# A change to a kernel

A Trainium2 kernel in raw Bass. Each change is traced through the code before it is run; then its result is given, and at the end why.

## The inputs

From the reference program:

~~~python
kernel_name = 'mk_gnn_resnorm_d4_gnn_r8_1d0580'
~~~

The reference program's inputs, by name, type and shape:

~~~text
x: float32 [6250, 64]
src: int32 [206250]
dst: int32 [206250]
edge_attr_16: float32 [206250, 16]
edge_attr_32: float32 [206250, 32]
L0_gnn_W1: float32 [160, 64]
L0_gnn_b1: float32 [64]
L0_gnn_W2: float32 [64, 64]
L0_gnn_b2: float32 [64]
L1_gnn_W_l: float32 [64, 64]
L1_gnn_b_l: float32 [64]
L1_gnn_W_r: float32 [64, 64]
L1_gnn_b_r: float32 [64]
L1_gnn_W_e: float32 [16, 64]
L1_gnn_att: float32 [4, 16]
L1_gnn_bias: float32 [64]
L1_gnn_gamma: float32 [64]
L1_gnn_beta: float32 [64]
L2_gnn_W: float32 [64, 64]
L2_gnn_a: float32 [128]
~~~

## The kernel

This version passes the check below. Parts that the changes do not touch are left out, as marked.

~~~python
import numpy as np
import concourse.bass as bass
from concourse import mybir
from contextlib import ExitStack
F32 = mybir.dt.float32
BF16 = mybir.dt.bfloat16
I32 = mybir.dt.int32
ALU = mybir.AluOpType
ACT = mybir.ActivationFunctionType
AX = mybir.AxisListType.X
P = 128
N = 6250
E = 206250
D = 64
HEADS = 4
B = 7
Q = 4
GQ = 8
U = 8
NB = -(-E // (P * B))
NT = NB * B
# ... lines 22 to 29 left out
HI = -(-(N + 1) // P)
# ... lines 31 to 35 left out
LAST_C = -(-NB // P)
# ... lines 37 to 44 left out
KEYS = 2 * HI
# ... lines 46 to 48 left out
BUILD = {"mlp": (36, NB, 9, 0), "gatv2": (0, NB, 5, 1755), "gat": (0, 216, 9, 2910)}
NSP = 2910 + 216 * 9
assert all(BUILD[a][3] + (BUILD[a][1] - BUILD[a][0]) * BUILD[a][2] == BUILD[b][3]
           for a, b in (("mlp", "gatv2"), ("gatv2", "gat"))) and NSP >= NS
# ... lines 53 to 57 left out
class Layer:
    def __init__(self, index, name, gathered, window, attr, heads, gather_table, window_table):
        self.index = index
        self.name, self.gathered, self.window, self.attr, self.heads = name, gathered, window, attr, heads
# ... lines 62 to 64 left out
        self.parts = 3 if window == D else 1
        self.win_dt = BF16 if self.parts == 3 else F32
def in_slot(slot):
    return 16 * sum(min(B, ETILES - n * B) for n in range(slot, NB, GQ))
class Batch:
    def __init__(self, loop, c):
        self.loop, self.c = loop, c
        self.q = c % Q
        self.n = loop * U + c
        self.turn = loop * (U // Q) + c // Q
        self.gq = c % GQ
        self.gturn = loop * (U // GQ) + c // GQ
    def __add__(self, d):
        return Batch(self.loop, self.c + d)
    def exists(self):
        return not isinstance(self.n, int) or 0 <= self.n < NB
    def used(self, back=0):
        return self.n + 1 - back
    def landed(self, dmas=1):
        return (self.turn + 1) * (16 * dmas)
    def tiles(self):
        return min(B, ETILES - self.n * B) if isinstance(self.n, int) else B
# ... lines 87 to 90 left out
def wait(eng, sem, count):
    if not isinstance(count, int) or count > 0:
        eng.wait_ge(sem, count)
def over_batches(first, step, eng, start):
    loops = (NB - start) // U - 1
    for n in range(first, start):
        step(Batch(0, n))
# ... lines 98 to 104 stand in the diff
def load_windows(nc, eng, L, S, win, win_in, b, tiles):
    _, bases = nc.values_load_multi_w_load_instructions(
        S["base_row"][0:1, bass.ds(b.n * B + tiles[0], len(tiles))], engines=[eng.engine], min_val=0, max_val=N,
        skip_runtime_bounds_check_because="they are destinations, which lie in 0..N")
    for j, base in zip(tiles, bases):
        eng.dma_start(win[:, b.q, j, :], L.window_table[bass.ds(base, P), :]).then_inc(win_in[b.q], 16)
def edge_pass(nc, L, S, hist):
# ... lines 112 to 117 stand in the diff
        def sb(name, shape, dt=F32):
            return ctx.enter_context(nc.sbuf_tensor(f"{L.name}_{name}", shape, dt))
        def pb(name, shape):
            return ctx.enter_context(nc.psum_tensor(f"{L.name}_{name}", shape, F32))
        def sem(name):
            return ctx.enter_context(nc.semaphore(f"{L.name}_{name}"))
# ... lines 124 to 130 left out
        sums = [pb(f"sums{n}", [P, 512]) for n in range(2)]
        in_psum = pb("in_psum", [P, 2 * 512])
        consts, att_of = in_psum[:, 0:CONSTS // 2].bitcast(BF16), in_psum[:, 2 * 512 - D:2 * 512]
        rel_of, iota_of, lane_of = (consts[:, o:o + w] for o, w in ((0, NT), (NTP, P), (NTP + P, 1)))
        if L.window:
            hot = sb("hot", [P, Q, B, P], L.win_dt)
            win = sb("win", [P, Q, B, L.parts * L.window], L.win_dt)
            z = [pb(f"z{n}", [P, 512]) for n in range(2)]
            zs = sb("zs", [P, Q, B * L.window])
            act_out = sb("act_out", [P, Q, B * L.window])
        if ax:
            attrT = sb("attrT", [P, Q, len(groups), P])
        if soft:
            logits = sb("logits", [P, Q, B * H]) if H > 1 else act_out
            edges = sb("edges", [B * H, Q, 2, P])
            segmax = sb("segmax", [B * H, Q, P])
            diff = sb("diff", [P, Q, B * H])
            msg = sb("msg", [P, Q, B, L.msg])
            turned_ps = pb("turned_ps", [P, 512])
            lt_ps = turned_ps[0:B * H, 0:P]
            mb_all = turned_ps[:, P:P + 2 * P]
            mb_ps = mb_all[:, 0:B * H]
            mb_cols = B * H + B * H % 2
        if hist:
            hot_hi = sb("hot_hi", [P, 2, B, HI], BF16)
            hot_lo = sb("hot_lo", [P, 2, B, P], BF16)
            count_ps = pb("count_ps", [P, 512])
            step_rows = sb("step_rows", [P, HALF, ROW_W], BF16)
# ... lines 159 to 165 left out
                "p (b e) -> p b e", e=P)
            mixed = S["masks"][:, :, :, :].rearrange("p r a e -> p (r a e)").bitcast(BF16)[:, 0:HALF * P].rearrange(
                "p (b e) -> p b e", e=P)
        build_from, build_end, per_batch, first_step = BUILD[L.name]
        build_groups = [(k, min(GROUP, per_batch - k)) for k in range(0, per_batch, GROUP)]
        build_ps = pb("build_ps", [P, 512])
        hot_src = sb("hot_src", [P, 2, per_batch, P], BF16)
        hot_key = sb("hot_key", [P, 2, per_batch, KEYS], BF16)
        block_out = sb("block_out", [P, 2, per_batch * KEYS], BF16)
        gathered = [S[f"gathered{q}"] for q in range(GQ)]
        rel_in = [sem(f"rel_in{q}") for q in range(Q)]
# ... lines 177 to 183 left out
        act_done = sem("act_done")
        if L.window:
            win_in = [sem(f"win_in{q}") for q in range(Q)]
            hot_made = sem("hot_made")
            z_made = sem("z_made")
        if ax:
            attr_in = [sem(f"attr_in{q}") for q in range(Q)]
        if soft:
# ... lines 192 to 195 left out
            logits_turned = sem("logits_turned")
            prefix_done = sem("prefix_done")
            max_ready = sem("max_ready")
            max_turned = sem("max_turned")
            diff_ready = sem("diff_ready")
            weights_ready = sem("weights_ready")
# ... lines 202 to 204 left out
        blocks_copied = sem("blocks_copied")
# ... lines 206 to 213 left out
        lg_ready = (logits_ready if H > 1 else act_done) if soft else None
        block = ctx.enter_context(nc.Block())
        start = 40 if hist else GQ
        def builds(b):
            return not isinstance(b.n, int) or build_from <= b.n < build_end
        def first_of(b):
            return b.loop * (U * per_batch) + ((b.c - build_from) * per_batch + first_step)
        def built(b, groups=0, back=0):
            return (b.n + (1 - build_from - back)) * len(build_groups) - (len(build_groups) - groups if groups else 0)
# ... lines 223 to 227 left out
        def _(sp):
            def step(i):
                b = i + 2
                if b.exists():
                    wait(sp, masks_made, b.used(Q))
# ... lines 233 to 235 left out
                    if L.window:
                        wait(sp, z_made, b.used(Q))
                        if ax:
                            sp.dma_start(attrT[0:ax * groups[0][1], b.q, :, :],
# ... lines 240 to 250 stand in the diff
                                 block_out[:, o.c % 2, :]).then_inc(blocks_out[o.c % 2], 16)
                if hist and isinstance(i.n, int) and i.n == 1:
# ... lines 253 to 255 left out
                if hist and isinstance(i.n, int) and i.n == 7:
# ... lines 257 to 260 left out
                if soft and b.exists():
                    wait(sp, max_ready, b.used(Q))
# ... lines 263 to 265 left out
                if isinstance(i.n, int):
                    later_writes(i.n)
            def later_writes(n):
# ... lines 269 to 274 left out
                fills = range(NB - 7, NB - 3) if hist else range(1, 9, 2)
# ... lines 276 to 281 left out
            for n in range(NB - Q, NB):
# ... lines 283 to 289 left out
        def _(pool):
            freed = {"mlp": z_added, "gatv2": None, "gat": None, "mean": sums_made}[L.name]
            freed = freed or msg_ready
            for n in range(NB):
                b = Batch(0, n)
                if hist and n in STEPS_AT:
# ... lines 296 to 300 left out
                    for j in range(m):
                        pool.indirect_dma_start(
                            out=step_rows[:, j, :], out_offset=None, in_=S["tile_rows"],
# ... lines 304 to 309 stand in the diff
                        out=G[:, b.gq, j * L.gathered:(j + 1) * L.gathered], out_offset=None, in_=L.gather_table,
                        in_offset=bass.IndirectOffsetOnAxis(ap=S["src_cols"][:, t:t + 1], axis=0)
                    ).then_inc(gathered[b.gq], 16)
        @block.vector
        def _(dve):
            def one_hots(b):
                wait(dve, rel_in[b.q], b.landed())
                wait(dve, z_made, b.used(Q))
                nc.vector.tensor_tensor(hot[:, b.q, :, :], relv[:, b.q, :, :],
                                        bc(lane_of, 2, [P, B, P]), ALU.is_equal).then_inc(hot_made, 1)
            def same_destination(b):
                wait(dve, rel_in[b.q], b.landed())
                wait(dve, sums_made, b.used(Q))
                nc.vector.tensor_tensor(same[:, b.q, :, :], relv[:, b.q, :, :],
                                        bc(rel_of[:, bass.ds(b.n * B, B)], 2, [P, B, P]),
                                        ALU.is_equal).then_inc(masks_made, 1)
            def add_gathered(b):
                wait(dve, gathered[b.gq], b.rows_landed(L.index))
                wait(dve, z_made, b.used())
                if not soft:
                    wait(dve, act_done, b.used(Q))
                w = L.window
                made = z[b.q % 2][:, 0:B * w]
                total = made if soft else zs[:, b.q, :]
# ... lines 334 to 336 left out
            def leaky(b):
                wait(dve, below_made, b.used())
                nc.vector.scalar_tensor_tensor(out=act_out[:, b.q, :], in0=zs[:, b.q, :], scalar=1.0 - SLOPE,
                                               in1=z[b.q % 2][:, 0:B * L.window], op0=ALU.mult, op1=ALU.add
                                               ).then_inc(act_done, 1)
            def prefix(b):
                wait(dve, logits_turned, b.used())
                wait(dve, edges_in[b.q], b.landed())
                nc.vector.tensor_tensor_scan(lt_ps, edges[:, b.q, 0, :], lt_ps, 0.0, ALU.add, ALU.max
                                             ).then_inc(prefix_done, 1)
                wait(dve, prefix_done, b.used())
                wait(dve, max_turned, b.used(Q))
                nc.vector.tensor_tensor_scan(segmax[:, b.q, ::-1], edges[:, b.q, 1, ::-1], lt_ps[:, ::-1],
                                             0.0, ALU.add, ALU.max).then_inc(max_ready, 1)
            def heads_dot(b):
                wait(dve, act_done, b.used())
# ... lines 353 to 355 left out
                wait(dve, att_done, b.used())
                nc.vector.tensor_reduce(logits[:, b.q, :],
                                        zs[:, b.q, :].rearrange("p (r c) -> p r c", c=D // H), AX, ALU.add
                                        ).then_inc(logits_ready, 1)
            def subtract_max(b):
                wait(dve, max_turned, b.used())
                wait(dve, weights_ready, b.used(Q))
                nc.vector.tensor_tensor(diff[:, b.q, :], logits[:, b.q, :], mb_ps, ALU.subtract
                                        ).then_inc(diff_ready, 1)
            def weigh(b):
                wait(dve, weights_ready, b.used())
                c = D // H
                nc.vector.tensor_tensor(
                    msg[:, b.q, :, 0:D].rearrange("p b (h c) -> p b h c", c=c),
                    Gv[:, b.gq, :, 0:D].rearrange("p b (h c) -> p b h c", c=c),
                    bc(msg[:, b.q, :, D:D + H], 3, [P, B, H, c]), ALU.mult).then_inc(msg_ready, 1)
            def count(b):
                wait(dve, hist_used, b.used(2))
# ... lines 374 to 376 left out
                                        bc(S["lo_cols"][:, bass.ds(b.n * B, B)], 2, [P, B, P]), ALU.is_equal
                                        ).then_inc(hist_ready, 1)
            def step(i):
                if L.window and (i + 1).exists():
                    one_hots(i + 1)
                if i.exists():
# ... lines 383 to 401 stand in the diff
                    count(i)
                if hist and isinstance(i.n, int):
                    step_work(i.n)
                if i.exists() and builds(i):
                    build_hots(i)
            def build_hots(b):
                if hist and isinstance(b.n, int) and b.n == build_from:
                    dve.wait_ge(cols_copied, 2 * (len(LO_TURNS) + len(KEY_TURNS)))
                wait(dve, blocks_made, built(b, back=2))
                cols = bass.ds(first_of(b), per_batch)
                nc.vector.tensor_tensor(hot_src[:, b.c % 2, :, :], bc(iota_of, 1, [P, per_batch, P]),
                                        bc(S["src_lo"][:, cols], 2, [P, per_batch, P]), ALU.is_equal)
                nc.vector.tensor_tensor(hot_key[:, b.c % 2, :, :], bc(iota_of[:, 0:KEYS], 1, [P, per_batch, KEYS]),
                                        bc(S["keys"][:, cols], 2, [P, per_batch, KEYS]), ALU.is_equal
                                        ).then_inc(hots_made, 1)
            chain = Chain(dve, chain_s) if hist else None
            def step_work(n):
# ... lines 419 to 427 left out
                if n == 5:
                    dve.wait_ge(step_turned, 1)
                    v.memset(step_carry[:, 0:1], 0.0)
                    chain(v.tensor_copy(step_carry[:, 1:SB + 1], build_ps[:, D:D + SB]))
                    chain(v.tensor_tensor_scan(step_carry[:, 1:SB + 1], step_carry[:, 1:SB + 1],
                                               step_carry[:, 1:SB + 1], 0.0, ALU.max, ALU.max))
                    chain(v.tensor_tensor(S["step_t"][:, :], build_ps[:, 0:SB], step_carry[:, 0:SB], ALU.max))
                    v.tensor_copy(step_idx[:, :], S["step_t"][:, :]).then_inc(step_found, 1)
                for h, (k, m) in enumerate(HALVES):
                    off, rho_h, mixed_h = step_off[:, k:k + m], rho[:, 0:m, :], mixed[:, 0:m, :]
                    if n == KEYS_AT[h]:
# ... lines 439 to 441 left out
                        chain(v.tensor_tensor(off, S["step_t"][:, k:k + m], S["step_no"][:, k:k + m], ALU.subtract))
# ... lines 443 to 449 left out
                    if n == KEYS_AT[h] + 2:
                        if h:
                            dve.wait_ge(turned_s, len(LO_TURNS) + len(KEY_TURNS))
                        chain(v.scalar_tensor_tensor(out=mixed_h, in0=rho_h, scalar=1.0, in1=rho_h,
                                                     op0=ALU.subtract, op1=ALU.mult))
# ... lines 455 to 461 left out
            if soft:
# ... lines 463 to 465 left out
            if hist:
                dve.wait_ge(hist_used, NB)
                nc.vector.tensor_copy(S["counts"][:, :], count_ps[0:HI, 0:P])
        @block.scalar
        def _(act):
            def copy_sums(b):
                wait(act, sums_made, b.used())
                wait(act, stored[b.q], b.landed_before())
                act.activation(outv[:, b.q, :, 0:L.msg],
                               sums[b.q % 2][:, 0:B * L.msg].rearrange("p (b w) -> p b w", b=B), ACT.Copy
                               ).then_inc(sums_copied, 1)
            def nonlinear(b):
                wait(act, z_added, b.used())
                if soft:
                    wait(act, logits_ready if H > 1 else act_done, b.used(Q))
                    act.activation(zs[:, b.q, :], z[b.q % 2][:, 0:B * L.window], ACT.Relu, scale=-1.0
                                   ).then_inc(below_made, 1)
                else:
                    wait(act, sums_made, b.used(Q))
                    act.activation(act_out[:, b.q, :], zs[:, b.q, :], ACT.Relu).then_inc(act_done, 1)
            def exponentiate(b):
                wait(act, diff_ready, b.used())
                wait(act, sums_made, b.used(Q))
                wait(act, stored[b.q], b.landed_before())
                act.activation(outv[:, b.q, :, L.msg:L.row],
                               mb_ps.rearrange("p (b h) -> p b h", h=H), ACT.Copy)
                act.activation(msg[:, b.q, :, D:D + H],
                               diff[:, b.q, :].rearrange("p (b h) -> p b h", h=H), ACT.Exp
                               ).then_inc(weights_ready, 1)
            def copy_block(b, g):
                k, m = build_groups[g]
                wait(act, blocks_made, built(b, g + 1))
                if g == 0:
                    wait(act, blocks_out[b.c % 2], (b.loop * (U // 2) + (b.c - build_from) // 2) * 16)
                act.activation(block_out[:, b.c % 2, k * KEYS:(k + m) * KEYS], build_ps[:, 0:m * KEYS], ACT.Copy
                               ).then_inc(blocks_copied, 1)
            def copy_cols(n):
                for h, (k, m) in enumerate(HALVES):
                    for to, turns in ((S["src_lo"], LO_TURNS), (S["keys"], KEY_TURNS)):
                        if n - TURN_AT[h] in turns:
# ... lines 506 to 508 left out
                            act.activation(to[:, (k + g) * P:(k + g + w) * P], build_ps[:, 0:w * D].bitcast(BF16),
                                           ACT.Copy).then_inc(cols_copied, 1)
# ... lines 511 to 521 stand in the diff
                    copy_cols(i.n)
                w = i + 2
# ... lines 524 to 531 stand in the diff
            ident = S["ident"]
            def make_z(b):
                wait(pe, hot_made, b.used())
                wait(pe, win_in[b.q], b.landed(B))
                wait(pe, act_done if soft else z_added, b.used(2))
                w = L.window
                if ax:
                    wait(pe, attr_in[b.q], b.landed())
                for t0, nt in groups or [(0, B)]:
                    if ax:
                        g = groups.index((t0, nt))
                        pe.matmul(z[b.q % 2][:, t0 * w:(t0 + nt) * w], attrT[0:nt * ax, b.q, g, :],
                                  S["attr_w"][ax][0:nt * ax, 0:nt * w], start=True, stop=True)
                    for j in range(t0, t0 + nt):
                        for part in range(L.parts):
                            last = pe.matmul(z[b.q % 2][:, j * w:(j + 1) * w], hot[:, b.q, j, :],
                                             win[:, b.q, j, part * w:(part + 1) * w],
                                             start=not ax and part == 0, stop=True, skip_group_check=True)
                last.then_inc(z_made, 1)
            def turn_max(b):
                wait(pe, max_ready, b.used())
                wait(pe, diff_ready, b.used(1))
                wait(pe, weights_ready, b.used(1))
                pe.matmul(mb_all[:, 0:mb_cols], segmax[:, b.q, :], ident[0:B * H, 0:mb_cols], start=True, stop=True
# ... lines 556 to 563 stand in the diff
                if soft:
                    wait(pe, msg_ready, b.used())
                elif L.window:
                    wait(pe, act_done, b.used())
                else:
                    wait(pe, gathered[b.gq], b.rows_landed(L.index))
                wait(pe, sums_copied, b.used(2))
                for j in range(B):
                    if soft:
                        rhs = msg[:, b.q, j, :]
                    elif L.window:
                        rhs = act_out[:, b.q, j * D:(j + 1) * D]
                    else:
                        rhs = Gv[:, b.gq, j, :]
                    last = pe.matmul(sums[b.q % 2][:, j * L.msg:(j + 1) * L.msg], same[:, b.q, j, :], rhs,
                                     start=True, stop=True)
                last.then_inc(sums_made, 1)
            def add_counts(b):
                wait(pe, hist_ready, b.used())
                for j in range(B):
                    first = isinstance(b.n, int) and b.n == 0 and j == 0
                    final = isinstance(b.n, int) and b.n == NB - 1 and j == B - 1
                    last = pe.matmul(count_ps[0:HI, 0:P], hot_hi[:, b.c % 2, j, :], hot_lo[:, b.c % 2, j, :],
                                     start=first, stop=final, skip_group_check=True)
                last.then_inc(hist_used, 1)
            def build_block(b, g):
                k, m = build_groups[g]
                wait(pe, hots_made, built(b) // len(build_groups) if isinstance(b.n, int)
                     else b.n + (1 - build_from))
                wait(pe, blocks_copied, built(b, g + 1) - 1)
                for j in range(m):
                    last = pe.matmul(build_ps[:, j * KEYS:(j + 1) * KEYS], hot_src[:, b.c % 2, k + j, :],
                                     hot_key[:, b.c % 2, k + j, :], start=True, stop=True)
                last.then_inc(blocks_made, 1)
            def turn_steps(n):
                if n == 4:
                    pe.wait_ge(step_scanned, 1)
                    pe.transpose(build_ps[:, 0:SB], step_run[:, :], ident[0:SB, 0:SB])
                    pe.matmul(build_ps[:, D:D + SB], step_last[:, :], ident[0:SB, 0:SB], start=True, stop=True
                              ).then_inc(step_turned, 1)
                for h, (k, m) in enumerate(HALVES):
                    for source, turns in ((step_rows, LO_TURNS), (mixed, KEY_TURNS)):
                        if n - TURN_AT[h] in turns:
# ... lines 607 to 612 left out
                            turned = build_ps[:, :].bitcast(BF16)
# ... lines 614 to 616 left out
                            last.then_inc(turned_s, 1)
            def step(i):
                p = i + (-1)
                if p.exists() and builds(p):
                    build_block(p, 0)
                if soft and p.exists():
                    turn_max(p)
                if L.window and (i + 1).exists():
# ... lines 625 to 632 stand in the diff
                    turn_steps(i.n)
                if p.exists() and builds(p) and len(build_groups) > 1:
# ... lines 635 to 647 left out
def prepare(nc, L, S, A):
    ctx = ExitStack()
    with ctx:
        def sb(name, shape, dt=F32):
            return ctx.enter_context(nc.sbuf_tensor("prep_" + name, shape, dt))
        def sem(name):
            return ctx.enter_context(nc.semaphore("prep_" + name))
# ... lines 655 to 777 left out
        def _(pool):
# ... lines 779 to 785 left out
            chain(pool.memset(S["ident"][:, :], 0.0))
            chain(pool.affine_select(out=S["ident"][:, :], in_=S["ident"][:, :], compare_op=ALU.not_equal, fill=1.0,
# ... lines 788 to 807 left out
        def _(dve):
# ... lines 809 to 812 left out
            v.tensor_tensor(f["rel"][:, :, :], f["dst"][:, :, :], f["dst"][:, :, 0:1].to_broadcast([P, RB, P]),
                            ALU.subtract).then_inc(rel_ready, 1)
            chain(v.tensor_scalar(hi_int[:, :, :], f["dst"][:, :, :], 1.0 / P, 127.0 / 256.0, ALU.mult,
                                  ALU.subtract))
# ... lines 817 to 822 left out
            v.tensor_copy(S["ident_bf"][:, :], S["ident"][:, :])
# ... lines 824 to 834 left out
            chain(v.tensor_scalar(tile_at[:, :], f["dst"][:, :, 0], 0.5, 0.25, ALU.mult, ALU.subtract))
# ... lines 836 to 841 left out
            chain(v.tensor_scalar(hi_int[:, :, :], f["src"][:, :, :], 1.0 / P, 127.0 / 256.0, ALU.mult, ALU.subtract))
# ... lines 843 to 852 left out
            v.tensor_scalar(both, both, 1.0, BIG, ALU.subtract, ALU.mult)
# ... lines 854 to 863 left out
            v.tensor_tensor(S["through"][:, :], last_a[:, :], last_b[:, :], ALU.is_equal)
        @block.scalar
        def _(act):
# ... lines 867 to 875 left out
            act.activation(f["src"][:, :, :], rows["src"][:, :, :], ACT.Copy).then_inc(src_made, 1)
            act.wait_ge(rel_ready, 1)
            act.activation(rel_bf[:, :, :], f["rel"][:, :, :], ACT.Copy).then_inc(rel_made, 1)
            tables(range(FIRST_CHUNKS))
            for n, (k, r) in enumerate(jobs[SRC_JOBS:]):
                m = min(SG, RB - r)
                act.wait_ge(turned_made, SRC_JOBS + n + 1)
                act.activation(cols[k][:, r * P:(r + m) * P], turned[n % 2][:, 0:m * P], ACT.Copy
# ... lines 884 to 889 left out
        def _(pe):
# ... lines 891 to 899 left out
            for n, (k, r) in enumerate(jobs):
# ... lines 901 to 903 left out
                for j in range(m):
                    last = pe.transpose(turned[n % 2][:, j * P:(j + 1) * P], f[k][:, r + j, :], S["ident"][:, :])
# ... lines 906 to 908 left out
            pe.transpose(scores_ps[0:D, 0:D], S["w3"][:, 0:D], S["ident"][0:D, 0:D]).then_inc(w3_turned, 1)
# ... lines 910 to 912 left out
class Rank:
    def __init__(self, nc, ctx, S):
        def sb(name, shape, dt=F32):
            return ctx.enter_context(nc.sbuf_tensor("rank_" + name, shape, dt))
        def sem(name):
            return ctx.enter_context(nc.semaphore("rank_" + name))
        self.nc, self.S = nc, S
        self.ones, self.upto, self.before = sb("ones", [HI, P]), sb("upto", [HI, P]), sb("before", [HI, 1])
        self.last, self.first, self.whole = sb("last", [P, HI]), sb("first", [P, HI]), sb("whole", [P, HI], I32)
# ... lines 922 to 924 left out
    def on_vector(self, dve, chain, ranked):
        v, S = self.nc.vector, self.S
# ... lines 927 to 934 left out
        chain(v.tensor_scalar(self.last[:, :], self.ps[:, 2 * P:2 * P + HI], 1.0, None, ALU.subtract))
        chain(v.tensor_tensor(self.first[:, :], self.last[:, :], S["degree"][:, :], ALU.subtract))
        chain(v.tensor_scalar(self.first[:, :], self.first[:, :], 1.0, None, ALU.add))
        for e, t in ((self.first, self.tile_f), (self.last, self.tile_l)):
            chain(v.tensor_scalar(self.whole[:, :], e[:, :], 1.0 / P, 127.0 / 256.0, ALU.mult, ALU.subtract))
            chain(v.tensor_copy(t[:, :], self.whole[:, :]))
        v.tensor_tensor(S["spans"][:, :], self.tile_l[:, :], self.tile_f[:, :], ALU.is_gt)
        chain(v.tensor_scalar(self.whole[:, :], self.tile_l[:, :], 1.0 / B, 3.0 / B, ALU.mult, ALU.subtract))
# ... lines 943 to 949 left out
    def on_tensor(self, pe):
        ps, S, upto = self.ps, self.S, self.upto
# ... lines 952 to 954 left out
        pe.transpose(ps[:, P:P + HI], S["counts"][:, :], S["ident"][0:HI, 0:HI])
        pe.transpose(ps[:, 2 * P:2 * P + HI], upto[:, :], S["ident"][0:HI, 0:HI]).then_inc(self.turned, 1)
class Projection:
    def __init__(self, nc, ctx, name, S, jobs):
        self.nc, self.S, self.jobs = nc, S, jobs
# ... lines 960 to 966 left out
    def on_tensor(self, pe, numbers):
        for n in numbers:
            _, k, m, source, _, _ = self.jobs[n]
            wait(pe, self.turned_copied, n - 1)
            for j in range(m):
                last = pe.transpose(self.turned[n % 2][:, j * P:(j + 1) * P], source[:, k + j, :],
                                    self.S["ident"][:, :])
# ... lines 974 to 982 left out
    def on_scalar(self, act, numbers):
        for n in numbers:
# ... lines 985 to 987 left out
            act.activation(self.lhsT[:, n % 2, 0:m * P], self.turned[n % 2][:, 0:m * P], ACT.Copy
# ... lines 989 to 1005 left out
class Tables:
    def __init__(self, nc, ctx, L, S, projection):
        self.nc, self.L, self.S, self.projection = nc, L, S, projection
# ... lines 1009 to 1013 left out
        if L.parts == 3:
            self.parts = ctx.enter_context(nc.sbuf_tensor(n + "_parts", [P, 2, CHUNK, 3 * L.window], BF16))
            self.rounded = ctx.enter_context(nc.semaphore(n + "_rounded"))
            self.left = ctx.enter_context(nc.semaphore(n + "_left"))
    def on_vector(self, dve, c):
        v, L, q = self.nc.vector, self.L, c % 2
# ... lines 1020 to 1029 left out
        if L.parts == 3:
            g, w = L.gathered, L.window
            left = self.table[:, q, 0:m0, g:g + w]
            for part in range(2):
                out = left if part == 0 else self.parts[:, q, 0:m0, 2 * w:3 * w]
                dve.wait_ge(self.rounded, 2 * c + part + 1)
                v.tensor_tensor(out, left, self.parts[:, q, 0:m0, part * w:(part + 1) * w], ALU.subtract
                                ).then_inc(self.left, 1)
    def on_scalar(self, act, c):
        L, q = self.L, c % 2
        if L.parts != 3:
            return
        m0, g, w = CHUNKS[c][1], L.gathered, L.window
        act.wait_ge(self.filled, c + 1)
        wait(act, self.stored[q], 16 * self.stores * (c // 2))
        for part in range(2):
            if part:
                act.wait_ge(self.left, 2 * c + 1)
            act.activation(self.parts[:, q, 0:m0, part * w:(part + 1) * w], self.table[:, q, 0:m0, g:g + w],
                           ACT.Copy).then_inc(self.rounded, 1)
    def store(self, eng, c):
        L, q = self.L, c % 2
        k0, m0 = CHUNKS[c]
        g, w = L.gathered, L.window
# ... lines 1054 to 1060 left out
        else:
            with self.nc.allow_non_contiguous_dma(reason="a column of the window table"):
# ... lines 1063 to 1071 left out
def dense(nc, L, S, nxt):
    soft = L.heads > 0
    H, M, K = L.heads, L.msg, KN
    T, C = S["T_" + L.name], S["C_" + L.name]
    ctx = ExitStack()
    with ctx:
        def sb(name, shape, dt=F32):
            return ctx.enter_context(nc.sbuf_tensor(f"{L.name}_d_{name}", shape, dt))
        def sem(name):
            return ctx.enter_context(nc.semaphore(f"{L.name}_d_{name}"))
# ... lines 1082 to 1090 left out
        if soft:
# ... lines 1092 to 1123 left out
        if L.name == "gat":
            neg = sb("neg", [P, K, D])
            elu_in, clipped, elu_out = sem("elu_in"), sem("clipped"), sem("elu_out")
        if nxt.window:
# ... lines 1128 to 1143 left out
        counts = [min(P, NB - c * P) for c in range(LAST_C)]
        Tv = T.rearrange("(n p b) w -> n p (b w)", p=P, b=B)
        turns = []
        for c in range(LAST_C):
            for j0 in range(0, B, SG):
                turns.append((tail_sums, tails, c, j0, min(SG, B - j0)))
                if soft:
                    turns.append((tail_max, wide, c, j0, min(SG, B - j0)))
        backs = [(s, r, min(SG, RB - r)) for r in range(0, RB, SG) for s in (("state", "top") if soft else ("state",))]
# ... lines 1153 to 1158 left out
        def _(sp):
            if not nxt.window:
# ... lines 1161 to 1183 left out
        def _(pool):
# ... lines 1185 to 1192 left out
            early = EARLY_SOFT if soft else EARLY
# ... lines 1194 to 1204 left out
        def _(pe):
# ... lines 1206 to 1208 left out
            if soft:
                pe.wait_ge(wide_made, 1)
            for n, (dst, src, c, j0, m) in enumerate(turns):
                wait(pe, copied, n - 1)
                k = counts[c]
                for j in range(m):
                    last = pe.transpose(ps[n % 2][0:M, j * P:j * P + k], src[0:k, c, j0 + j, 0:M],
                                        S["ident"][0:k, 0:k])
# ... lines 1217 to 1219 left out
            for n, (s, r, m) in enumerate(backs):
                wait(pe, back_copied, n - 1)
                src = state if s == "state" else top
                for j in range(m):
                    last = pe.transpose(ps[n % 2][:, j * P:j * P + M], src[:, (r + j) * P:(r + j + 1) * P],
                                        S["ident"][0:M, 0:M])
# ... lines 1226 to 1247 left out
        def _(act):
            for n, (dst, src, c, j0, m) in enumerate(turns):
# ... lines 1250 to 1252 left out
                act.activation(
                    dst[:, t0:t0 + k * B].rearrange("f (n b) -> f b n", b=B)[:, j0:j0 + m, :],
                    ps[n % 2][0:M, 0:m * P].rearrange("f (b n) -> f b n", b=m)[:, :, 0:k], ACT.Copy
                ).then_inc(copied, 1)
            if soft:
# ... lines 1258 to 1260 left out
            for n, (s, r, m) in enumerate(backs):
# ... lines 1262 to 1264 left out
                act.activation(rows[:, r:r + m, to],
                               ps[n % 2][:, 0:m * P].rearrange("p (r f) -> p r f", r=m)[:, :, part], ACT.Copy
# ... lines 1267 to 1282 left out
            for c in range(NCH + 2):
                if c < NCH and L.name == "gat":
# ... lines 1285 to 1305 left out
        def _(dve):
# ... lines 1307 to 1310 left out
            def scan_soft():
# ... lines 1312 to 1324 left out
                chain(v.tensor_scalar(gate[:, :], S["through"][0:M, :], 1.0, BIG, ALU.subtract, ALU.mult))
# ... lines 1326 to 1328 left out
                chain(v.tensor_tensor(tail_max[:, :], tail_max[:, :], fade[:, :], ALU.subtract))
                chain(v.tensor_tensor(gate[:, 1:NT], fade[:, 0:NT - 1], fade[:, 1:NT], ALU.subtract))
# ... lines 1331 to 1333 left out
                v.tensor_tensor(gate[:, 1:NT], fade[:, 1:NT], S["through"][0:M, 1:NT], ALU.mult)
# ... lines 1335 to 1340 left out
            def softmax_sums(g):
# ... lines 1342 to 1351 left out
                v.tensor_tensor(weight[:, 0, s, :], last_tile[:, :, M:L.row], up, ALU.subtract)
                v.tensor_tensor(weight[:, 1, s, :], carried_top[:, s, :], up, ALU.subtract).then_inc(shifted, 1)
# ... lines 1354 to 1367 left out
            def batch_norm():
# ... lines 1369 to 1377 left out
                for c in range(NCH):
                    s = span(c)
                    v.tensor_tensor(nodes[:, s, :], nodes[:, s, :], bc(mean[:, :], 1, [P, s.stop - s.start, D]),
                                    ALU.subtract).then_inc(bn_centred, 1)
# ... lines 1382 to 1393 left out
            def combine(c):
# ... lines 1395 to 1399 left out
                if not soft:
# ... lines 1401 to 1403 left out
                elif L.name == "gat":
# ... lines 1405 to 1435 left out
            if soft:
                v.tensor_scalar(unspanned[:, :], S["spans"][:, 0:K], 1.0, BIG, ALU.subtract, ALU.mult)
# ... lines 1438 to 1442 left out
                v.tensor_tensor_scan(state[:, 1:NT], S["through"][0:M, 0:NT - 1], tail_sums[:, 0:NT - 1], 0.0,
                                     ALU.mult, ALU.add).then_inc(scanned, 1)
# ... lines 1445 to 1469 left out
OLD_Q = 4
# ... lines 1471 to 1481 left out
def mean_layer(nc, L, S, out):
    H = len(MEAN_HALVES)
    ctx = ExitStack()
    with ctx:
        def sb(name, shape, dt=F32):
            return ctx.enter_context(nc.sbuf_tensor(f"{L.name}_{name}", shape, dt))
        def sem(name):
            return ctx.enter_context(nc.semaphore(f"{L.name}_{name}"))
# ... lines 1490 to 1505 left out
        old = sb("old", [P, OLD_Q, D])
# ... lines 1507 to 1513 left out
        turned_ps = ctx.enter_context(nc.psum_tensor(f"{L.name}_turned_ps", [P, 512], F32))
# ... lines 1515 to 1566 left out
        def _(pe):
# ... lines 1568 to 1580 left out
            pe.matmul(turned_ps[0:MROWS, 0:H], twice[:, :, :].rearrange("c s r -> c (s r)"),
                      S["ident"][0:H, 0:H], start=True, stop=True).then_inc(turned, 1)
# ... lines 1583 to 1601 left out
        def _(act):
            for i, (k, m) in enumerate(PARTS_OF):
                act.activation(parts[:, k:k + m, 0:D], X[:, k:k + m, :], ACT.Copy).then_inc(rounded, 1)
                act.wait_ge(lessened, 2 * i + 1)
                act.activation(parts[:, k:k + m, W:W + D], left[:, k:k + m, :], ACT.Copy).then_inc(rounded, 1)
# ... lines 1607 to 1616 left out
            for c in range(H + 2):
                if c < H:
# ... lines 1619 to 1621 left out
                    act.activation(totals[0:w, c % OLD_Q, :], z[c % 2][0:w, 0:W], ACT.Copy).then_inc(copied, 1)
# ... lines 1623 to 1728 left out
def build(nc, A, out):
# ... lines 1730 to 1738 left out
    with ctx:
        def sb(name, shape, dt=F32):
            return ctx.enter_context(nc.sbuf_tensor(name, shape, dt))
        row = D + 2 * HEADS
        S = {
            "X": sb("X", [P, KP, D]), "work": sb("work", [P, KN, D]),
            "src_cols": sb("src_cols", [P, NTP], I32), "rel_bf": sb("rel_bf", [P, RB, P], BF16),
            "hi_cols": sb("hi_cols", [P, NTP], BF16), "lo_cols": sb("lo_cols", [P, NTP], BF16),
            "base_row": sb("base_row", [1, NTP], I32),
            "iota": sb("iota", [P, P], BF16), "lanes": sb("lanes", [P, P], BF16),
            "ident": sb("ident", [P, P]), "ident_bf": sb("ident_bf", [P, P], BF16),
            "tri": sb("tri", [HI, HI]), "ones": sb("ones", [P, P]), "counts": sb("counts", [HI, P]),
            "through": sb("through", [D + HEADS, NT]), "carry_row": sb("carry_row", [P, RB], I32),
# ... lines 1752 to 1768 left out
        for L in layers:
# ... lines 1770 to 1774 left out
        for L, weights, cols, bias in zip(layers, ("w1", "wlr", "w3"), (2 * D, 2 * D, D + 2), ("bias0", "bias1", None)):
# ... lines 1776 to 1778 left out
        for n, L in enumerate(layers[:3]):
# ... lines 1780 to 1813 left out
~~~

## The check

Each version is built for the chip and then run in the instruction-level simulator with its race detector on. The run must end, and the outputs must be finite and agree with the reference within bounds. A version can fail by a data race, a semaphore race, a deadlock, NaN or inf, wrong values, a read of memory that it has not written, or a refusal by the build. The simulator fills memory that was never written with NaN and refuses most reads of bytes that still belong to an earlier tile. The race detector takes semaphore waits and drains, with what follows from them, as order. Queue order serves between TensorE's matmuls and transposes, except in the row-tile case below; on another engine it does not order a compute instruction's write after an earlier compute instruction's read, whatever the distance. It also counts as data races, when nothing orders them, two engines on one PSUM bank and 32-partition quadrant, reads included; two matmuls from different row tiles of one tiling mode into one bank and quadrant; and two Pool instructions in which different Q7 cores both read or both write the same 16 partitions, the cores being counted from each operand's start partition. A wait on an engine's compute instruction covers its earlier compute instructions. Most reads of SBUF or PSUM bytes last written under another tensor's name are refused, padding included.

## Change 1, to the kernel above

~~~diff
--- before.py
+++ after.py
@@ -98,7 +98,7 @@
     with eng.Fori(0, loops) as it:
         for c in range(U):
             step(Batch(it, start + c))
-    for n in range(start + loops * U, NB + 2):
+    for n in range(start + loops * U, NB + 3):
         step(Batch(0, n))
 def bc(ap, axis, shape):
     return ap.unsqueeze(axis).to_broadcast(shape)
@@ -112,6 +112,7 @@
     soft = L.heads > 0
     H = L.heads
     ax = L.attr
+    sums_after = 2 if soft else 1
     groups = {0: [], 32: [(0, 4), (4, 3)], 16: [(0, 7)]}[ax]
     ctx = ExitStack()
     with ctx:
@@ -240,11 +241,12 @@
                                          S["attr"][ax][bass.ds(b.n, 1), :, :, :].rearrange("n g r e -> r (n g) e")
                                          ).then_inc(attr_in[b.q], 16)
                         load_windows(nc, sp, L, S, win, win_in, b, range(0, SP_TILES))
-                o = i + (-2)
+                o = i + (-1 - sums_after)
                 if o.exists():
                     wait(sp, sums_copied, o.used())
                     sp.dma_start(Tv[bass.ds(o.n, 1), :, :].rearrange("a p w -> p (a w)"),
                                  out_rows[:, o.q, :]).then_inc(stored[o.q], 16)
+                o = i + (-2)
                 if o.exists() and builds(o):
                     wait(sp, blocks_copied, built(o))
                     sp.dma_start(S["blocks"][:, bass.ds(first_of(o) * KEYS, per_batch * KEYS)],
@@ -304,6 +306,8 @@
                             in_offset=bass.IndirectOffsetOnAxis(ap=step_idx[:, k + j:k + j + 1], axis=0)
                         ).then_inc(S["steps_in"], 16)
                 wait(pool, freed, b.used(GQ))
+                if L.window:
+                    wait(pool, z_made, b.used(1))
                 for j in range(b.tiles()):
                     t = n * B + j
                     pool.indirect_dma_start(
@@ -383,19 +387,19 @@
                     if L.window:
                         add_gathered(i)
                 if soft:
-                    p = i + (-1)
+                    p, d = i + (-1), i + (-2)
+                    if d.exists():
+                        subtract_max(d)
                     if p.exists():
                         prefix(p)
                     if i.exists():
                         leaky(i)
                     if i.exists() and H > 1:
                         heads_dot(i)
-                    if p.exists():
-                        subtract_max(p)
                     if i.exists():
                         same_destination(i)
-                    if p.exists():
-                        weigh(p)
+                    if d.exists():
+                        weigh(d)
                 elif i.exists():
                     same_destination(i)
                 if hist and i.exists():
@@ -511,11 +515,12 @@
             def step(i):
                 if L.window and i.exists():
                     nonlinear(i)
-                old = i + (-2)
+                old = i + (-1 - sums_after)
                 if old.exists():
                     copy_sums(old)
-                    if builds(old) and len(build_groups) > 1:
-                        copy_block(old, 1)
+                old = i + (-2)
+                if old.exists() and builds(old) and len(build_groups) > 1:
+                    copy_block(old, 1)
                 if (i + (-1)).exists() and builds(i + (-1)):
                     copy_block(i + (-1), 0)
                 if hist and isinstance(i.n, int):
@@ -524,8 +529,8 @@
                 if L.window and w.exists():
                     wait(act, z_made, w.used(Q))
                     load_windows(nc, act, L, S, win, win_in, w, range(SP_TILES, B))
-                if soft and (i + (-1)).exists():
-                    exponentiate(i + (-1))
+                if soft and (i + (-2)).exists():
+                    exponentiate(i + (-2))
             over_batches(-2, step, act, start)
         @block.tensor
         def _(pe):
@@ -556,8 +561,7 @@
                           ).then_inc(max_turned, 1)
             def turn_logits(b):
                 wait(pe, lg_ready, b.used())
-                wait(pe, diff_ready, b.used(1))
-                wait(pe, weights_ready, b.used(1))
+                wait(pe, max_ready, b.used(1))
                 pe.transpose(lt_ps, logits[:, b.q, :], ident[:, :]).then_inc(logits_turned, 1)
             def make_sums(b):
                 wait(pe, masks_made, b.used())
@@ -625,8 +629,8 @@
                     make_z(i + 1)
                 if soft and i.exists():
                     turn_logits(i)
-                if p.exists():
-                    make_sums(p)
+                if (i + (-sums_after)).exists():
+                    make_sums(i + (-sums_after))
                 if hist and p.exists():
                     add_counts(p)
                 if hist and isinstance(i.n, int) and i.n < start:
~~~

### Trace

1. The hunks, in order.
- `over_batches`: the tail runs to step NB+2; NB = ceil(206250/896) = 231.
- `sums_after` is 2 for soft layers, 1 otherwise.
- SP: the store of `out_rows` moves to batch i-3 (soft); the block store stays at i-2.
- Pool: the gather of batch n gains `wait(pool, z_made, b.used(1))`.
- DVE: `subtract_max` moves to the front and to i-2, `weigh` to i-2; touches `diff`, `logits`, `mb_ps`, `msg`, `G`.
- ACT: `copy_sums` at i-3 (soft), `exponentiate` at i-2; `copy_block(old, 1)` stays at i-2.
- PE: `turn_logits` drops the `diff_ready` and `weights_ready` waits and gains `max_ready`; touches `lt_ps` in `turned_ps`.
- PE: `make_sums` at i-2 (soft).

2. Loop range. With start 8, loops = 223//8 - 1 = 26 and the tail runs 216..233; with start 40, loops = 22 and the tail also begins at 216. The dynamic steps end at 215, so offsets +2 and -3 give 217 and, at step 8, batch 5; all exist. The last store, batch 230, falls on step 233, which the new bound includes. Non-soft layers get an empty step 233 as far as printed; the batch tests in `later_writes` are left out. For the non-soft layer `-1 - sums_after` is -2, as before.

3. Queue order for a soft layer at step i.
- PE: build_block(i-1, 0), turn_max(i-1), make_z(i+1), turn_logits(i), make_sums(i-2), and build_block(i-1, 1) last where there are two groups.
- DVE: one_hots(i+1), add_gathered(i), subtract_max(i-2), prefix(i-1), leaky(i), heads_dot(i), same_destination(i), weigh(i-2), build_hots(i).
- ACT: nonlinear(i), copy_sums(i-3), copy_block, window loads (i+2), exponentiate(i-2).

4. Can the waits form a cycle? `b.used(1)` is n, meaning batch n-1 is done.
- turn_max(i-1) needs prefix(i-1), subtract_max(i-2) and exponentiate(i-2), all of step i.
- subtract_max(i-2) needs turn_max(i-2) from PE step i-1; prefix(i-1) needs turn_logits(i-1) from PE step i-1.
- exponentiate(i-2) sits last on ACT. Ahead of it, nonlinear(i) needs add_gathered(i), which needs make_z(i) from step i-1 and the gather i. copy_sums(i-3) needs make_sums(i-3) from PE step i-1. copy_block(i-1, 0) needs build_block(i-1, 0), issued ahead of turn_max. The loads wait `z_made` for batch i-2.
- Groups: 9·98·4 = 3528 bytes exceeds a bank, 5·98·4 = 1960 fits. copy_block(i-2, 1) needs build_block(i-2, 1) from the end of PE step i-1, whose lines are left out and unchanged.
- Gather i now needs `z_made` ≥ i, that is make_z(i-1) from step i-2, and `msg_ready` for batch i-8. Both lie earlier.
- turn_logits(i) needs leaky/heads_dot(i) and prefix(i-1); neither needs later PE work. weigh(i-2) needs exponentiate(i-2). make_sums(i-2) needs `sums_copied` for i-4 from ACT step i-1.
Every edge points backwards, so the printed waits do not deadlock.

5. `turned_ps` is one `[P, 512]` fp32 tensor, one 2 KiB bank. `lt_ps` is columns 0..127 on partitions 0..B·H-1 (28 with four heads, 7 with one); `mb_ps` starts at column 128 on all 128 partitions. Both include quadrant 0. The Trainium skill, "PSUM — Partial Sum Buffer", states that two engines on one bank and quadrant collide even at disjoint columns, and that guarding goes by bank and quadrant, not by address. Each cross-engine pair on this bank therefore needs an order.

6. PE turn_logits(i) against the readers of `mb_ps`. It follows turn_max(i-1) in the PE queue, and turn_max(i-1) waited for `diff_ready` ≥ i-1 and `weights_ready` ≥ i-1, covering subtract_max(i-2) and exponentiate(i-2). The next reader is subtract_max(i-1) in DVE step i+1. It waits `max_turned` ≥ i and `weights_ready` for batch i-5.
Is subtract_max(i-1) ordered with turn_logits(i)? Before it DVE runs add_gathered(i+1), waiting on `z_made` for make_z(i+1), which precedes turn_logits(i) on PE. One_hots(i+2) waits `z_made` for i-2. `logits_turned` is awaited only in prefix(i), after subtract_max(i-1). In the other direction, turn_logits(i) waits `lg_ready` ≥ i+1 and `max_ready` ≥ i, both raised in DVE step i, before subtract_max(i-1).
Could the gather wait carry the order? Gather i+1 waits make_z(i) and weigh(i-7); both precede turn_logits(i). `rel_in` for i+2 comes from SP step i, whose load waits on same_destination(i-2) and follows the issue of the store of batch i-4 in SP's queue; earlier too.
With i = 1: turn_logits(1) waits `lg_ready` ≥ 2, `max_ready` ≥ 1. subtract_max(0) at DVE step 2 waits `max_turned` ≥ 1 after `z_made` ≥ 3; its second wait has count -3 and is skipped. The PE write of `lt_ps` and the DVE read of `mb_ps` are unordered in one bank, quadrant 0. The old `wait(pe, diff_ready, b.used(1))` gave exactly this order.

7. ACT exponentiate(i-2) against DVE prefix(i-1). The Copy reads `mb_ps`; the scans read and write `lt_ps`. exponentiate(i-2) waits `diff_ready` ≥ i-1, raised by subtract_max(i-2), the instruction just before prefix(i-1). prefix waits `logits_turned` ≥ i, `edges_in`, `prefix_done`, and `max_turned` for i-5. `logits_turned` ≥ i comes from turn_logits(i-1), which no longer waits on `weights_ready`; through turn_max(i-2) it covers only exponentiate(i-3). At step 2, exponentiate(0) waits `diff_ready` ≥ 1 while prefix(1) waits `logits_turned` ≥ 2. Nothing on ACT step 2 waits for `prefix_done` or `max_ready`; nonlinear(2) waits add_gathered(2) only. ScalarE and VectorE meet in the bank unordered, on every batch through 229.

8. Other pairs on the bank. turn_max(i-1) follows prefix(i-1) by `max_ready` ≥ i. prefix(i) follows turn_max(i-1) because `logits_turned` ≥ i+1 covers earlier PE instructions. turn_logits(i) overwrites `lt_ps` after the second scan of i-1 by the new `max_ready` wait. These close.

9. SBUF slots, briefly. `msg` slot q: exponentiate(b) waits `sums_made` for b-4, and weigh(b) follows through `weights_ready`. `same` is rewritten after `sums_made` for b-4: same_destination(i) needs make_sums(i-4) from step i-2. `outv` is guarded by `stored[b.q]` in both writers; `landed_before` is left out. The store of batch i-6 that exponentiate(i-2) needs is issued at SP step i-3. `G` is freed by `msg_ready`, still raised by weigh. `sums` banks alternate under `wait(pe, sums_copied, b.used(2))`. No buffer, shape or operand is new, so space is unchanged.

10. Weighing. The first layer has no heads and runs as before apart from the pool wait and an empty step. In the first soft layer, the unordered pairs of steps 6 and 7 on the `turned_ps` bank arise at batches 0 and 1, and the lack of order holds on every schedule. No deadlock, stale read or build refusal precedes them. The forecast is a PSUM bank conflict reported as a data race, first turn_logits(1) against subtract_max(0).

Verdict before the run: it fails with a data race (chance of passing: 4 in 100).

### Result

The version failed with a data race.

~~~text
PsumBankConflict: PSUM bank conflict (core 0): DVE READ(gatv2_turned_ps) and the earlier PE WRITE(gatv2_turned_ps) both use PSUM bank 6, partitions 0-31, and nothing orders them: the earlier instruction is PE instruction #10851 and engine DVE is only synchronized with PE instructions through #10850.
Prior Instruction I-25577 :  PE Matmult wait:S[gatv2_max_ready]>=1 out=[dt.float32@gatv2_turned_ps_set:[[512, 28], [1, 128]]] in=[dt.float32@ident_set:[[128, 128], [1, 128]], dt.float32@gatv2_logits_set+28:[[112, 128], [1, 28]]] start_tensor_calc=True stop_tensor_calc=True is_transpose=True tile_size=(128, 32) tile_position=(0, 0)  update:S[gatv2_logits_turned]++1
Current Instruction I-23189 : DVE TensorTensor wait:S[gatv2_max_turned]>=1 out=[dt.float32@gatv2_diff_set:[[112, 128], [1, 28]]] in=[dt.float32@gatv2_logits_set:[[112, 128], [1, 28]], dt.float32@gatv2_turned_ps_set+128:[[512, 128], [1, 28]]] op=AluOpType.subtract  update:S[gatv2_diff_ready]++1
  Fi
~~~

## Trying a fix

Step 6 found it: bank 6 holds `turned_ps`; PE #10851 is `turn_logits(1)`, and the DVE read is `subtract_max(0)`, covered only through #10850. Step 7's ACT/DVE pair is also open. Running `prefix(p)` before `subtract_max(d)` orders both; no separate bank is needed.

~~~diff
--- before.py
+++ after.py
@@ -389,8 +389,8 @@
                 if soft:
                     p, d = i + (-1), i + (-2)
+                    if p.exists():
+                        prefix(p)
                     if d.exists():
                         subtract_max(d)
-                    if p.exists():
-                        prefix(p)
                     if i.exists():
                         leaky(i)
~~~

`prefix(i-1)` waits `logits_turned`, so `subtract_max(i-2)` follows `turn_logits(i-1)`. `exponentiate(i-2)` then follows both scans through `diff_ready`, and `turn_max(i-1)` waits for both readers before the next PE writes. Apart from build_block(i-1, 0), issued ahead of turn_max(i-1), those waits reach only PE step i-1, so no cycle appears. At step 232 no further transpose exists. Counts and space stay the same. The remaining risk is a fault in left-out lines or in a later layer, hidden until now; a pass is likely. Chance of passing: 88 in 100.

The patched version passed the check.

The run confirms that the order holds in every layer under this check; it was not run on a chip. The patch cures the fault: the bank's users on different engines now follow one another by semaphore. It gives up `subtract_max(d)` ahead of `prefix(p)`, so `subtract_max` and `exponentiate` of a batch follow the next batch's scans. The lag of two batches and the shortened waits of `turn_logits` stay. No other printed place needs mending.

## Why change 1 failed

By the Trainium skill, "PSUM — Partial Sum Buffer", two engines on one bank and quadrant need an order even at disjoint columns. Before the change, `turn_logits` waited on `diff_ready` and `weights_ready` of the batch before, which put both readers of `mb_ps` ahead of the next transpose and its scans. A chip can be harmed too: by that page, an overlap raises `PSUM_COLLISION` and the reader mostly gets wrong data.

The trace in hindsight. Step 6 decided it and named the exact pair, and steps 5 and 8 hold with it.

The second fault, from step 7, was not run to a report. By the code the patched version does not have it: `exponentiate(i-2)` waits for `subtract_max(i-2)`, which now follows `prefix(i-1)`.

Steps 2, 4 and 9 rested on left-out lines (`later_writes`, the second `build_block`, `landed_before`). The first run stopped at the conflict. The patched version passed with those lines in place, so they held no fault that the check reports.

To carry over. When a pipeline stage moves by a batch or a wait is dropped, list every view that shares a PSUM bank and a 32-partition quadrant with the moved access, and find an order through semaphore waits or drains for each cross-engine pair, disjoint columns included.
